# A change to a kernel

A Trainium2 kernel in raw Bass. Each change is traced through the code before it is run; then its result is given, and at the end why.

## The inputs

The reference program's inputs, by name, type and shape:

~~~text
x: float32 [4, 512, 512]
ctx_1024: float32 [4, 512, 256]
mask_BxS2_bf1: bool [4, 512]
L0_attn_Wq_w: float32 [512, 512]
L0_attn_Wq_b: float32 [512]
L0_attn_Wk_w: float32 [32, 512]
L0_attn_Wk_b: float32 [32]
L0_attn_Wv_w: float32 [32, 512]
L0_attn_Wv_b: float32 [32]
L0_xattn_Wq: float32 [128, 256]
L0_xattn_bq: float32 [128]
L0_xattn_Wk: float32 [128, 256]
L0_xattn_bk: float32 [128]
L0_ffn_gate_up_packed: int32 [2816, 64]
L0_ffn_gate_up_scales: float16 [4, 2816]
L0_ffn_down_packed: int32 [512, 176]
L0_ffn_down_scales: float16 [11, 512]
L1_attn_Wqkv_w: float32 [1536, 512]
L1_attn_Wqkv_b: float32 [1536]
L1_attn_out_w: float32 [512, 512]
L1_attn_out_b: float32 [512]
L1_xattn_Wq: float32 [512, 2048]
L1_xattn_Wk: float32 [256, 1024]
L1_xattn_Wv: float32 [256, 1024]
L1_xattn_Wo: float32 [2048, 512]
L1_ffn_Wr: float32 [32, 512]
L1_ffn_U: float32 [32, 512, 16]
L1_ffn_V: float32 [32, 16, 512]
L1_ffn_attr: float32 [32, 32]
L1_ffn_Wa: float32 [1, 32]
~~~

## The kernel

This version passes the check below. Parts that the changes do not touch are left out, as marked.

~~~python
from collections import namedtuple
from contextlib import ExitStack
import concourse.bass as bass
from concourse import mybir
P = 128
F32 = mybir.dt.float32
F32R = mybir.dt.float32r
BF16 = mybir.dt.bfloat16
F16 = mybir.dt.float16
I32 = mybir.dt.int32
U32 = mybir.dt.uint32
U8 = mybir.dt.uint8
# ... lines 13 to 15 left out
B, S, D = 4, 512, 512
QT = S // P
T = B * QT
KC = D // P
TOK = B * S
# ... lines 21 to 24 left out
class State:
    def __init__(self, nc, ctx):
        self.nc, self.ctx, self.used, self.taken, self.chain, self.links = nc, ctx, 0, [], None, 0
    def sem(self, name):
        self.used += 1
        self.taken.append(self.nc.alloc_semaphore(name=f"{name}_{self.used}"))
# ... lines 31 to 39 left out
    def sems(self, *names):
        return [self.sem(n) for n in names]
def tensors(nc, stack):
    def sb(name, shape, dt):
        return stack.enter_context(nc.sbuf_tensor(name, shape, dt))
    def ps(name, shape, dt=F32):
        return stack.enter_context(nc.psum_tensor(name, shape, dt))
# ... lines 47 to 51 left out
    st.x_in = x_in
def layer0_attention(st, *args):
    st.l0_args = args
class PairAttention:
    R = 6
    def __init__(self, st, stack, name, q_dram, k_dram, v, per_head, out, written_out=0, between=lambda place: None):
        self.written_out, self.marked_before = written_out, {}
        self.st, self.q_dram, self.k_dram, self.v, self.per_head, self.out = st, q_dram, k_dram, v, per_head, out
        self.NP = B * NH // 2
        self.STK, self.W, self.KN = 3 * HD, 2 * HD, 2 if per_head else 1
        self.add = out is st.x
        self.maxed, self.max_read, self.ms_ready, self.mrow_turned, self.mrow_ready, self.scored, self.exp_done = \
            st.sems("maxed", "max_read", "ms_ready", "mrow_turned", "mrow_ready", "scored", "exp_done")
        self.weighed, self.oT_ready, self.turned, self.o_read, self.max_hi_done, self.rden_done, self.on_done = \
            st.sems("weighed", "oT_ready", "turned", "o_read", "max_hi_done", "rden_done", "on_done")
        self.ks_made, self.constants, self.v_staged = st.sems("ks_made", "constants", "v_staged")
        self.loaded = st.sems(*(f"qk_loaded_{s}" for s in range(self.R)))
# ... lines 69 to 82 left out
        self.max_bank = [ps(f"{name}_max_bank{g}", [P, S]) for g in range(3)]
# ... lines 84 to 87 left out
    def rounds(self, eng, body):
        R, NP = self.R, self.NP
# ... lines 90 to 107 left out
        for dst, part, src in ((self.qs[s], 0, q_src[0]), (self.ks[s], 2, k_src[0])):
# ... lines 109 to 126 left out
    def maximum(self, pe, p, s, j):
        n, q = j // QT, j % QT
        if j == 0:
            pe.wait_ge(self.loaded[s], 96 // self.R * (p - s) + 96)
        if j < 3:
            reached(pe, self.mrow_ready, 2 * (p - 1) if j == 2 else 0)
            reached(pe, self.max_read, 8 * p - (1, 0, 2)[j])
        else:
            pe.wait_ge(self.max_read, 8 * p + j - 2)
        pe.matmul(self.max_bank[j % 3][:], self.qs[s][0:self.STK, n, q * P:(q + 1) * P],
                  self.ks[s][0:self.STK, n % self.KN, :], start=True, stop=True).then_inc(self.maxed, 1)
# ... lines 138 to 170 left out
    def tensor(self, pe, beside=None, before_end=None):
        R = self.R
# ... lines 173 to 272 left out
    def normalise(self, dve, p):
        dve.wait_ge(self.rden_done, p + 1)
        if self.add:
            reached(dve, self.on_done, p)
        dve.tensor_tensor(self.on[:] if self.add else self.dest(p), self.o4[:, :, :, 0:HD],
                          self.rden[:].to_broadcast([P, QT, 2, HD]), ALU.mult).then_inc(self.o_read, 1)
# ... lines 279 to 309 left out
def persistent(st):
    sb, _ = tensors(st.nc, st.ctx)
    st.x = sb("x_res", [P, T, D], F32)
    st.ident = sb("ident", [P, P], F32)
    st.ident_r = sb("ident_r", [P, P], F32R)
def features(st, stack, name):
    st.xT_hi = sb_tensor(st.nc, stack, f"{name}_xT_hi", [P, KC, TOK], F32R)
    st.xT_lo = sb_tensor(st.nc, stack, f"{name}_xT_lo", [P, KC, TOK], F32R)
def column(v):
    return v.rearrange("(p a) -> p a", a=1)
class Ring:
    def __init__(self, st, name, banks, jobs):
        self.st, self.banks, self.jobs = st, banks, jobs
        self.turned, self.hi_done, self.lo_done = st.sems(f"{name}_turned", f"{name}_hi_done", f"{name}_lo_done")
    def turn(self, pe, j):
        sources, hi, lo = self.jobs[j]
# ... lines 326 to 333 left out
    def view(self, j):
        sources, hi, lo = self.jobs[j]
# ... lines 336 to 342 left out
    def take_lo(self, dve, j):
        sources, hi, lo = self.jobs[j]
# ... lines 345 to 350 left out
class Norm:
    def __init__(self, st, stack, name, xn):
        sb, _ = tensors(st.nc, stack)
        self.st, self.name = st, name
# ... lines 355 to 368 left out
    def stats(self, dve, g, tiles):
        for t in range(tiles.start, tiles.stop):
            self.tile_stats(dve, t)
        self.combine(dve, g, tiles)
    def tile_stats(self, dve, t):
        self.last_stats = dve.bn_stats(self.bn[:, t, :], self.st.x[:, t, :])
    def combine(self, dve, g, tiles):
        self.groups[g] = tiles
        bn, mv = self.bn[:, tiles, :], self.mv[:, :, tiles]
        self.link(dve, self.last_stats)
        mean_e, m2_e, mean_o, m2_o = (bn[:, :, k] for k in (1, 2, 4, 5))
        self.link(dve, dve.tensor_tensor(mv[:, 0, :], mean_e, mean_o, ALU.add))
        self.link(dve, dve.tensor_tensor(mv[:, 5, :], mean_e, mean_o, ALU.subtract))
        self.link(dve, dve.tensor_tensor(mv[:, 6, :], m2_e, m2_o, ALU.add))
        self.link(dve, dve.tensor_tensor(mv[:, 5, :], mv[:, 5, :], mv[:, 5, :], ALU.mult))
        self.link(dve, dve.tensor_scalar(mv[:, 6, :], mv[:, 6, :], 1.0 / D, 1e-5, ALU.mult, ALU.add))
        dve.scalar_tensor_tensor(mv[:, 1, :], mv[:, 5, :], 0.25, mv[:, 6, :], ALU.mult, ALU.add)\
            .then_inc(self.var_ready, 1)
# ... lines 387 to 395 left out
    def normalise(self, dve, t):
        dve.tensor_scalar(self.xn[t % len(self.xn)], self.st.x[:, t, :], self.mv[:, 3, t:t + 1], self.mv[:, 4, t:t + 1],
                          ALU.mult, ALU.add).then_inc(self.xn_ready, 1)
class PackedWeights:
    MAG, SIGN, BASE = 7 << 22, 1 << 31, 124 << 23
    def __init__(self, st, stack, I):
        sb, _ = tensors(st.nc, stack)
# ... lines 403 to 415 left out
        self.norm = Norm(st, stack, "ffn", None)
# ... lines 417 to 427 left out
        for part in range(2):
# ... lines 429 to 431 left out
        for part, rows in enumerate(self.scale_rows):
# ... lines 433 to 442 left out
    def unpack(self, dve, c, part, pieces=range(8)):
# ... lines 444 to 472 left out
def batch_tiles(b):
    return slice(b * QT, (b + 1) * QT)
def project_and_attend(st, Wq_w, Wq_b, Wk_w, Wk_b, Wv_w, Wv_b):
    nc, x_in = st.nc, st.x_in
# ... lines 477 to 480 left out
    st.carried = ExitStack()
    with ExitStack() as under:
        wT_hi, wT_lo = (sb_tensor(nc, under, f"l0_wT_{part}", [P, KC, NW], F32R) for part in ("hi", "lo"))
    with ExitStack() as under:
        sb_tensor(nc, under, "ffn_x_under", [P, 2 * KC * NW])
        st.ffn_x = [sb_tensor(nc, under, f"ffn_xA_{part}", [P, 2, KC, S], F32R) for part in ("hi", "lo")]
    with ExitStack() as under:
        st.fa_xT1 = [sb_tensor(nc, under, f"fa_xT1_{part}", [P, KC, S], F32R) for part in ("hi", "lo")]
    later = sb_tensor(nc, st.carried, "fa_raw", [P, 2 * KC * NW])
    with ExitStack() as under:
# ... lines 491 to 493 left out
        k_hi, k_lo = (sb_tensor(nc, under, f"l0_k_{part}", [HD, S], F32R) for part in ("hi", "lo"))
        q_hi, q_lo = ([sb_tensor(nc, under, f"l0_q_{part}{f}", [P, S], F32R) for f in range(KC)]
                      for part in ("hi", "lo"))
    room = 4 * (2 * KC * TOK + 4 * S + 2 * KC * S)
    fa_ctxT = [sb_tensor(nc, st.carried, f"fa_ctxT_{part}", [P, CC, TOK], F32R) for part in ("hi", "lo")]
    fa_wT = [sb_tensor(nc, st.carried, f"fa_wT_{part}", [P, CC, 2 * P], F32R) for part in ("hi", "lo")]
    st.fa_norm = Norm(st, st.carried, "fan", None)
    gate_up_packed, gate_up_scales, down_packed, down_scales = st.ffn_args
    pk = st.packed = PackedWeights(st, st.carried, gate_up_packed.shape[0] // 2)
    st.mix_bytes = 4 * (2 * CC * 2 * P + 13 * T)
    room -= 4 * 2 * CC * TOK + st.mix_bytes + pk.bytes
    st.fa_features = fa_ctxT, fa_wT
    st.fa_raw = (later[:, 0:T * C].rearrange("p (t c) -> p t c", t=T),
                 later[:, T * C:T * C + 2 * C].rearrange("p (n c) -> p n c", n=2))
    ctx_in, fa_Wq, fa_Wk = st.fa_inputs
    with ExitStack() as stack:
        sb, _ = tensors(nc, stack)
# ... lines 511 to 514 left out
        att = PairAttention(st, stack, "l0s", q_dram, k_dram, v, False, st.x, written_out=3)
        wq = att.pT[:, 0, :, :]
        pk.scale_room = att.on[:].rearrange("p q n d -> p (q n d)").bitcast(F16), att.oT
        norm = Norm(st, stack, "l0n", [att.pT[:, 1, s, :] for s in range(QT)])
# ... lines 519 to 528 left out
        ring = Ring(st, "l0r", att.max_bank, jobs)
# ... lines 530 to 532 left out
        for b in range(B):
            for c in range(CC):
                fa_jobs.append(([fa_ctx[:, b * QT + q, c * P:(c + 1) * P] for q in range(QT)],
                                *(x[:, c, b * S:(b + 1) * S] for x in fa_ctxT)))
        fa_ring = Ring(st, "fac", att.max_bank[0:2], fa_jobs)
# ... lines 538 to 542 left out
            return 2 * t + 2 if t < KC else t + KC + 1
        AFTER = ((), (0,), (1, 2), (3,), ())
# ... lines 545 to 551 stand in the diff
        pk_loaded, pk_scales_converted, pk_scales_made, pk_consts = st.sems(
            "pk_loaded", "pk_scales_converted", "pk_scales_made", "pk_consts")
        st.unpacking = mag_in, mag_ready, sgn_ready, csc_ready, f_ready, scaled, w_ready = st.sems(
            "mag_in", "mag_ready", "sgn_ready", "csc_ready", "f_ready", "scaled", "w_ready")
        st.fa_norm.begin(None)
        q_stored = st.sems(*(f"q_stored_{f}" for f in range(KC)))
        def sync(sp, load_more):
# ... lines 559 to 573 stand in the diff
            for b in range(B):
                cols = slice(b * S, (b + 1) * S)
                sp.wait_ge(klo_done, b + 1)
                for part, tile in enumerate((k_hi, k_lo)):
                    sp.dma_start(k_dram[part, :, cols], tile[:].bitcast(F32)).then_inc(k_stored, 16)
                for f in range(KC):
                    sp.wait_ge(lo_done, b * KC + f + 1)
                    for part, tile in enumerate((q_hi, q_lo)):
# ... lines 582 to 600 left out
        def gpsimd(pool):
            pool.memset(st.ident[:], 0.0).then_inc(made, 1)
            pool.wait_ge(made, 1)
            pool.affine_select(out=st.ident[:], in_=st.ident[:], compare_op=ALU.not_equal, fill=1.0, base=0,
                               pattern=[[-1, P]], channel_multiplier=1).then_inc(made, 1)
            pool.wait_ge(made, 2)
# ... lines 607 to 610 left out
        def tensor(pe, before_end):
# ... lines 612 to 632 left out
            def turn_v(b):
                pe.wait_ge(kv_ready, b + 1)
                reached(pe, v_read, b)
                if b == 2:
                    pe.wait_ge(pk_scales_converted, 2)
                    pk.turn_scales(pe, scale_bank, st.ident)
                for q in range(QT):
                    last = pe.transpose(v_bank[:, q * 2 * HD:(q + 1) * 2 * HD], kv32[:, q * P:(q + 1) * P],
                                        st.ident[0:2 * HD, 0:2 * HD])
                last.then_inc(v_turned, 1)
            def maxima(p, tiles):
# ... lines 644 to 650 stand in the diff
                turn_x(c)
            for b in range(B - 1):
                project(b, 0)
                project(b, 1)
                turn_v(b)
# ... lines 656 to 672 left out
            pe.wait_ge(ident_r_made, 1)
# ... lines 674 to 685 left out
                    pe.wait_ge(att.max_read, 8 * att.NP)
                fa_ring.turn(pe, j)
# ... lines 688 to 693 stand in the diff
                    reached(act, q_stored[f - 1], 32 * b)
                    act.activation(q_hi[f - 1][:], src[:], ACT.Identity, bias=bias[:, f - 1:f])\
# ... lines 696 to 702 left out
            norm.root(act, 0, batch_tiles(0))
# ... lines 704 to 729 left out
        def vector(dve, before_end):
# ... lines 731 to 734 left out
            def q_low(b, f):
                dve.wait_ge(hi_done, b * KC + f + 1)
                dve.scalar_tensor_tensor(q_lo[f][:], bank[(b * NF + f + 1) % 3][:], bias[:, f:f + 1],
                                         q_hi[f][:].bitcast(F32), ALU.add, ALU.subtract).then_inc(lo_done, 1)
            def take_v(b):
# ... lines 740 to 745 left out
                dve.tensor_copy(v[:, batch_tiles(b), 0, :],
                                v_bank[:, 0:QT * 2 * HD].rearrange("p (q d) -> p q d", q=QT)[:, :, HD:])\
# ... lines 748 to 754 stand in the diff
                    if b:
                        dve.wait_ge(ring.turned, job_of(t - QT) + 1)
                    norm.normalise(dve, t)
# ... lines 758 to 760 left out
            dve.wait_ge(made, 2)
            dve.tensor_copy(st.ident_r[:], st.ident[:]).then_inc(ident_r_made, 1)
# ... lines 763 to 840 left out
        st.l0_att, st.fa_ring = att, fa_ring
    return Program(sync, gpsimd, tensor, scalar, vector)
def feature_attention(st, ctx_in, Wq, bq, Wk, bk):
    st.fa_inputs = ctx_in, Wq, Wk
    st.fa_biases = bq, bk
def mix_by_context(st, bq, bk):
    nc = st.nc
    assert S == D
    with ExitStack() as stack:
        sb, ps = tensors(nc, stack)
        (ctxT_hi, ctxT_lo), (wT_hi, wT_lo) = st.fa_features
        st.ctx_turned = nc.dram_tensor("ctx_turned", (B, P, 2, CC, S), F32).ap()
# ... lines 853 to 855 left out
        xT = [sb(f"fa_xT0_{part}", [P, KC, S], F32R) for part in ("hi", "lo")], st.fa_xT1
# ... lines 857 to 859 left out
        norm = st.fa_norm
        norm.xn = [t[:] for t in xn]
        att, context_turned, CONTEXT_JOBS = st.l0_att, st.fa_ring.lo_done, len(st.fa_ring.jobs)
        hi = [sb(f"fa_hi{n}", [P, S], F32R) for n in range(2)]
        lo = [sb(f"fa_lo{n}", [P, S], F32R) for n in range(2)]
# ... lines 865 to 905 left out
        ring = Ring(st, "far", turn, jobs)
# ... lines 907 to 1018 left out
            def normalise(b, rows):
                act.wait_ge(rden_done, b + 1)
                for q in rows:
                    act.activation(prob[b % 2][:, q, :], prob[b % 2][:, q, :], ACT.Identity,
                                   scale=rden[:, q:q + 1]).then_inc(prob_ready, 1)
# ... lines 1024 to 1070 left out
        def vector(dve):
# ... lines 1072 to 1075 left out
            def maximum(b, q):
                dve.wait_ge(scored, QT * b + q + 1)
                reached(dve, exp_done, QT * (b - 1) + q + 1)
                dve.tensor_reduce(nmax[:, q:q + 1], energy[(QT * b + q) % 3][:], AX.X, ALU.max, negate=True)\
                    .then_inc(nmax_ready, 1)
# ... lines 1081 to 1084 left out
            def normalise(b, tiles=range(QT)):
                for q in tiles:
                    if b:
                        dve.wait_ge(ring.turned, at["x", b - 1, q] + 1)
                    norm.normalise(dve, b * QT + q)
# ... lines 1090 to 1094 left out
            def add(b, t):
                dve.wait_ge(worked, out_use(b, t) + 1)
                xt = st.x[:, b * QT + t, :]
# ... lines 1098 to 1222 left out
    st.load_mix_bias, st.before_mix = load_bias, (first_projection, first_exponential, first_normalise)
    st.features_ready, st.last_added = features_ready, added
    return Program(sync, None, tensor, scalar, vector)
def packed_ffn(st, *args):
    st.ffn_args = args
class Layer1:
    NT = 3 * KC
    QK = 2 * KC
    def __init__(self, st, Wqkv_w, Wqkv_b, out_w, out_b):
        nc, self.st = st.nc, st
# ... lines 1233 to 1235 left out
        with ExitStack() as under:
            sb, _ = tensors(nc, under)
            self.wv = [sb(f"l1_wv_{part}", [P, KC, D], F32R) for part in ("hi", "lo")]
# ... lines 1239 to 1245 left out
            self.xT = [[sb(f"l1_xT_{part}{n}", [P, KC, S], F32R) for part in ("hi", "lo")] for n in range(2)]
            sb("l1_staged", [P, 2 * QT * 2 * HD + QT * 2 * HD + 2 * QT * 4 * HD], F32)
            self.wqk = [sb(f"l1_wqk_{part}", [P, KC, 2 * D], F32R) for part in ("hi", "lo")]
# ... lines 1249 to 1260 left out
        with ExitStack() as under:
            sb, _ = tensors(nc, under)
# ... lines 1263 to 1265 left out
        with ExitStack() as under:
            sb, _ = tensors(nc, under)
            sb("l1_below", [P, 4 * D + D + 12 * D + 4 * KC * D + T * D + 7 * 256 + T * D], F32)
            self.ow_raw = sb("l1_ow_raw", [P, KC, D], F32)
            self.ow = [sb(f"l1_ow_{part}", [P, KC, D], F32R) for part in ("hi", "lo")]
# ... lines 1271 to 1273 left out
        self.after = [[[] for _ in range(self.NT)] for _ in range(B)]
# ... lines 1275 to 1295 left out
        self.ring = Ring(st, "l1r", self.att.max_bank[0:2], jobs)
# ... lines 1297 to 1301 left out
        self.bias_loaded, self.v_bias_loaded, self.out_loaded = st.sems(
            "l1_bias_loaded", "l1_v_bias_loaded", "l1_out_loaded")
# ... lines 1304 to 1316 left out
        att = self.att
# ... lines 1318 to 1337 left out
    def prepare_constants(self, pool):
        att = self.att
        att.make_constants(pool)
        pool.wait_ge(self.ring.turned, self.x_turned(B - 1))
# ... lines 1342 to 1375 left out
    def tensor(self, pe, late_freed):
        att = self.att
        self.turn(pe, ("w", 0))
        self.turn(pe, ("w", 1))
        for b in range(B):
            for n in range(self.NT):
# ... lines 1382 to 1386 left out
                if b == B - 1:
                    for p, j in self.maxima_after(n):
                        att.maximum(pe, p, p, j)
        att.max_rows(pe, 0, 0)
        pe.wait_ge(att.ks_made, 1)
        def turn_out_weights(p, place):
# ... lines 1393 to 1395 left out
            if j == 0:
                pe.wait_ge(self.out_loaded, 32)
# ... lines 1398 to 1403 stand in the diff
        for b in range(B):
            for n in range(self.NT):
# ... lines 1406 to 1411 left out
                if n == (4 if b == 0 else 3) and b + 1 < B:
                    self.norm.root(act, b + 1, batch_tiles(b + 1))
                for key in self.after[b][n]:
# ... lines 1415 to 1419 left out
    def take(self, dve, b, n):
        bank = self.bank[(self.NT * b + n) % 3]
        if n < self.QK:
            if b == 0 and n == 0:
                dve.wait_ge(self.bias_loaded, 16)
# ... lines 1425 to 1433 left out
    def normalise(self, dve, b, tiles):
        for q in tiles:
            if b:
                dve.wait_ge(self.ring.turned, self.at["x", b - 1, q] + 1)
            self.norm.normalise(dve, QT * b + q)
    def vector(self, dve, add_kept, wait_added):
        att = self.att
# ... lines 1441 to 1469 left out
def four_bit_ffn(st, *layer1_args):
# ... lines 1471 to 1475 left out
    with ExitStack() as stack:
# ... lines 1477 to 1494 left out
        x_later = [sb(f"ffn_xB_{part}", [P, 2, KC, S], F32R) for part in ("hi", "lo")]
# ... lines 1496 to 1503 left out
        turned, w_hi, turn_read = st.sems("turned", "w_hi", "turn_read")
# ... lines 1505 to 1508 left out
        ring = Ring(st, "ffr", turn, x_jobs)
        norm = pk.norm
# ... lines 1511 to 1516 left out
        def xt(part, b, k):
# ... lines 1518 to 1525 left out
        with nc.Block() as block:
            @block.gpsimd
            def _(pool):
# ... lines 1529 to 1535 left out
            def _(sp):
# ... lines 1537 to 1542 left out
            def _(pe):
# ... lines 1544 to 1656 left out
            def _(act):
# ... lines 1658 to 1750 left out
            def _(dve):
# ... lines 1752 to 1778 left out
                def take_lo(c, s, n):
                    dve.wait_ge(w_hi, 3 * c + n + 1)
                    hi, lo = (x[s][:, n, :, :].rearrange("p k f -> p (k f)") for x in (gu_hi, gu_lo))
# ... lines 1782 to 1892 left out
                def normalise(b, tiles):
                    for q in tiles:
                        dve.wait_ge(ring.turned, QT * (b - 2) + q + 1)
                        norm.normalise(dve, b * QT + q)
# ... lines 1897 to 1940 left out
def sb_tensor(nc, stack, name, shape, dt=F32):
    return stack.enter_context(nc.sbuf_tensor(name, shape, dt))
class Mixture:
    def __init__(self, st, Wr, U, V, attr, Wa, out):
        nc, self.st = st.nc, st
        self.Wr, self.U, self.V, self.attr, self.Wa, self.out = Wr, U, V, attr, Wa, out
        NS, R, AD = Wr.shape[0], U.shape[2], attr.shape[1]
# ... lines 1948 to 1950 left out
        with ExitStack() as under:
            sb, _ = tensors(nc, under)
# ... lines 1953 to 1955 left out
            self.u_parts = [sb(f"mix_u_{part}", [P, KC, F], F32R) for part in ("hi", "lo")]
            after_out = [sb(f"mix_after_out{n}", [P, S], F32R) for n in range(4)]
            self.wr_parts = [sb(f"mix_wr_{part}", [P, KC, P], F32R) for part in ("hi", "lo")]
# ... lines 1959 to 1972 left out
        with ExitStack() as under:
            sb, _ = tensors(nc, under)
            sb("mix_below", [P, 2 * KC * TOK + 17 * D], F32)
            gT_hi = [sb(f"mix_gT_hi{b}", [P, S], F32R) for b in range(B)]
# ... lines 1977 to 1979 left out
            over_attr = [sb(f"mix_over_attr{n}", [P, S], F32R) for n in range(2)]
            sb("mix_smalls", [P, D], F32)
            room = [sb(f"mix_room{n}", [P, S], F32R) for n in range(2)]
            self.sc = [sb("mix_sc0", [P, QT, NS], F32)]
            self.e = sb("mix_e", [P, QT, NS], F32)
            self.g = [sb(f"mix_g{n}", [P, QT, NS], F32) for n in range(2)]
# ... lines 1986 to 1996 stand in the diff
        self.wr_in, self.u_in, self.v_in, self.attr_in = st.sems("wr_in", "u_in", "v_in", "attr_in")
        self.wr_cleared, self.made, self.spread_made, self.cleared, self.v_hi_done, self.v_lo_done = st.sems(
            "wr_cleared", "made", "spread_made", "cleared", "v_hi_split", "v_lo_split")
        self.scales_ready, self.chain, self.aw_in, self.aw_out, self.e_in, self.e_out, self.g_ready = st.sems(
            "mix_scales_ready", "mix_chain", "aw_in", "aw_out", "e_in", "e_out", "g_ready")
        self.scored, self.sc_read, self.sc_turned, self.sc_taken, self.g_turned, self.gT_hi_done, self.gT_done = st.sems(
            "mix_scored", "sc_read", "sc_turned", "sc_taken", "g_turned", "gT_hi_done", "gT_done")
        self.hu_done, self.hu_copied, self.spread_done, self.z_made, self.z_hi_done, self.z_lo_done, self.out_done, \
            self.x_ready, self.stored = st.sems("hu_done", "hu_copied", "spread_done", "z_made", "z_hi_done",
                                                "z_lo_done", "mix_out_done", "x_ready", "stored")
    def begin(self, turn_banks, sc_bank, turn_bank, hu_bank, g_bank):
        st = self.st
        jobs, self.U_at, self.X_at = [], {}, {}
        def u_job(n):
            hi, lo = (w[:].rearrange("p c (s r) -> p r s c", r=self.R)[:, 4 * n:4 * n + 4] for w in self.u_parts)
# ... lines 2012 to 2030 left out
        self.ring = Ring(st, "mixr", turn_banks, jobs)
# ... lines 2032 to 2051 left out
    def make_number(self, pool):
        pool.iota(self.number[:, 0, :], pattern=[[1, self.NS]], base=0, channel_multiplier=0,
                  allow_small_or_imprecise_dtypes=True).then_inc(self.made, 1)
# ... lines 2055 to 2095 left out
    def turn_scores(self, pe, b):
        NS = self.NS
# ... lines 2098 to 2131 left out
        for m, part in enumerate(self.gT):
# ... lines 2133 to 2201 left out
    def normalise(self, act, t):
        act.wait_ge(self.scales_ready, 1 if t < 2 * QT else t // QT)
        if t >= QT:
            act.wait_ge(self.ring.turned, self.X_at[t - QT] + 1)
        act.activation(self.xn[t % QT], self.st.x[:, t, :], ACT.Identity, bias=self.norm.mv[:, 4, t:t + 1],
                       scale=self.norm.mv[:, 3, t:t + 1]).then_inc(self.norm.xn_ready, 1)
# ... lines 2208 to 2342 left out
    def take_gates_lo(self, dve, b):
        dve.wait_ge(self.gT_hi_done, b + 1)
        hi, lo = (part[b][0:self.NS, :] for part in self.gT)
# ... lines 2346 to 2356 left out
    def add(self, dve, b, q):
        dve.wait_ge(self.out_done, b * QT + q + 1)
        xt = self.st.x[:, b * QT + q, :]
# ... lines 2360 to 2426 left out
    st.xa_args = args
def routed_mixture(st, *args):
    st.stage(attend_and_mix, *st.xa_args, *args)
def attend_and_mix(st, ctx_in, mask, Wq, Wk, Wv, Wo, *mixture_args):
    nc = st.nc
    HX = 128
    G = Wk.shape[1] // HX
    NR = Wq.shape[1] // HX // G
# ... lines 2435 to 2437 left out
    with ExitStack() as stack:
# ... lines 2439 to 2441 left out
        ao, ow, out_bias = front.ao, front.ow, front.out_bias
        with ExitStack() as under:
            over, _ = tensors(nc, under)
# ... lines 2445 to 2453 left out
        PIECE = KC // 2 * NR * HX
# ... lines 2455 to 2457 left out
        q_w = [sb(f"xa_q_w{n}", [P, KC, NR * HX], F32R) for n in range(2)]
        o_w = [sb(f"xa_o_w{n}", [P, NR, D], F32R) for n in range(2)]
        def tile(name):
            return sb(f"xa_{name}", [P, S], F32R)
        k_hi, k_lo, vT = [tile("k_hi0")], [tile("k_lo0")], sb("xa_vT", [P, S], F32)
# ... lines 2463 to 2470 stand in the diff
        pT_hi = sb("xa_pT_hi", [P, QT - 1, S], F32R)
# ... lines 2472 to 2480 left out
        mask_in, mask_ready, maximum_next, rounding_next, raw_in_0, raw_in_1, split, weighed_first = st.sems(
            "mask_in", "mask_ready", "maximum_next", "rounding_next", "raw_in_0", "raw_in_1", "split", "weighed_first")
        k_done, k_hi_done, k_lo_done, vT_done, vT_copied, v_done, v_hi_done, v_lo_done, q_done, q_hi_done, \
            q_lo_done = st.sems("k_done", "k_hi_done", "k_lo_done", "vT_done", "vT_copied", "v_done", "v_hi_done",
                                "v_lo_done", "q_done", "q_hi_done", "q_lo_done")
        scored, maxed, exp_done, clamped, inverted, turned, pT_hi_done, pT_lo_done, weighed, o_hi_done, o_lo_done, \
            out_done, added = st.sems("scored", "maxed", "exp_done", "clamped", "inverted", "turned", "pT_hi_done",
                                      "pT_lo_done", "weighed", "o_hi_done", "o_lo_done", "out_done", "added")
        a_turned, a_hi_done, a_lo_done, op_done, op_read, biased, scales_ready = st.sems(
            "a_turned", "a_hi_done", "a_lo_done", "op_done", "op_read", "biased", "scales_ready")
        ctx_in = st.sems("ctx_in_0", "ctx_in_1", "ctx_in_later")
        norm.begin(xn)
        mixture.begin([bank_b, bank_a], s_bank[0], s_bank[1], t_bank, [o_bank, out_bank])
        ring = Ring(st, "xar", [o_bank, out_bank],
                    [([xn[t % QT][:, c * P:(c + 1) * P] for c in range(KC)],
                      *(x[:, :, t * P:(t + 1) * P] for x in (st.xT_hi, st.xT_lo))) for t in range(T)])
# ... lines 2497 to 2519 left out
        with nc.Block() as block:
            @block.sync
            def _(sp):
                def load(g, pieces=range(PIECES)):
                    for i in pieces:
# ... lines 2525 to 2537 left out
                        else:
                            sp.dma_start(raw[n][:], Wo[bass.ds((g * NR + i - 3) * HX, HX), :]).then_inc(raw_in[n], 16)
# ... lines 2540 to 2553 left out
                with sp.Fori(1, G) as g:
# ... lines 2555 to 2558 left out
            @block.gpsimd
            def _(pool):
# ... lines 2561 to 2569 stand in the diff
                            reached(pool, k_done, B * g)
                            reached(pool, vT_done, B * g)
                        elif i < 3:
                            parts = [w[:, (i - 1) * KC // 2:i * KC // 2, :].rearrange("p c f -> p (c f)")
                                     for w in q_w]
                            reached(pool, q_done, NR * B * g)
                        else:
                            parts = [w[:, i - 3, :] for w in o_w]
                            reached(pool, out_done, QT * (NR * B * g - NR + i - 2) if not is_first(g) else 0)
                        rounded(pool, parts[0], raw[n][:]).then_inc(split, 1)
# ... lines 2580 to 2589 stand in the diff
                pool.wait_ge(vT_done, NU)
                mixture.make_number(pool)
# ... lines 2592 to 2595 left out
                pool.wait_ge(weighed, NR * (NU - 1))
                mixture.round_spread(pool)
                pool.wait_ge(mixture.ring.turned, mixture.U_at[3] + 1)
                mixture.clear(pool, mixture.gT[0])
                pool.wait_ge(scored, units_q * NU - QT)
                mixture.clear(pool, mixture.gT[1][0:2])
# ... lines 2602 to 2605 left out
                pool.wait_ge(turned, units_q * NU)
                for c in range(3):
                    mixture.rest_values(pool, c)
                pool.wait_ge(weighed, NR * NU)
# ... lines 2610 to 2613 left out
            def _(pe):
# ... lines 2615 to 2640 left out
                def turn_v(u):
                    pe.wait_ge(vT_copied, u + 1)
                    for q in range(QT):
                        last = pe.transpose(bank_b[:, q * HX:(q + 1) * HX], vT[:, q * P:(q + 1) * P], st.ident[:])
                    last.then_inc(v_done, 1)
                def project_q(u, r, m0, m1):
                    cols = bass.ds(u % B * S, S)
                    pairs = [(w[:, c, r * HX:(r + 1) * HX], x[:, c, cols]) for c in range(KC)
                             for w, x in ((q_w[0], st.xT_hi), (q_w[0], st.xT_lo), (q_w[1], st.xT_hi))]
                    if m0 == 0:
                        pe.wait_ge(split, u // B * (2 * PIECES) + 6)
                        pe.wait_ge(ring.lo_done, QT * (u + 1) if isinstance(u, int) and u < B else T)
                        if r == 0:
                            pe.wait_ge(k_lo_done, u + 1)
                            reached(pe, q_lo_done, 2 * u)
                        else:
                            pe.wait_ge(k_lo_done, NU if is_last(u) else u + 2)
                    for m in range(m0, m1):
                        last = pe.matmul(bank_a[:], *pairs[m], start=(m == 0), stop=(m == 3 * KC - 1))
                    if m1 == 3 * KC:
                        last.then_inc(q_done, 1)
# ... lines 2662 to 2700 left out
                def unit(u, s):
                    for r in range(NR):
# ... lines 2703 to 2708 left out
                        def next_q(m0, m1):
                            if r == 0:
                                project_q(u, 1, m0, m1)
                            else:
                                project_q(u + 1, 0, m0, m1)
# ... lines 2714 to 2720 left out
                        if r == 0:
# ... lines 2722 to 2739 left out
                            if is_last(u):
                                pe.wait_ge(q_lo_done, NR * NU)
# ... lines 2742 to 2759 left out
                            mixture.turn_x(pe, 1)
                            weigh(u, s, r, 2)
# ... lines 2762 to 2772 stand in the diff
                            turn_probabilities(u, r, 2)
# ... lines 2774 to 2785 left out
                for t in range(T):
                    if t + 1 < T:
                        turn_a(t + 1)
# ... lines 2789 to 2800 stand in the diff
                mixture.tensor(pe, lambda q: project_out(NR * NU - 1, 1, q), (added, QT * NR * NU))
            @block.scalar
            def _(act):
# ... lines 2804 to 2807 left out
                def normalise(t):
                    if t % QT == 0:
                        act.wait_ge(scales_ready, t // QT + 1)
                    reached(act, ring.turned, t - QT + 1)
                    act.activation(xn[t % QT], st.x[:, t, :], ACT.Identity, bias=norm.mv[:, 4, t:t + 1],
                                   scale=norm.mv[:, 3, t:t + 1]).then_inc(norm.xn_ready, 1)
# ... lines 2814 to 2821 left out
                def take_v(u, s):
                    act.wait_ge(v_done, u + 1)
                    reached(act, weighed, NR * (u - 1))
                    act.activation(v_hi[s][:], bank_b[:], ACT.Copy).then_inc(v_hi_done, 1)
                def take_q(u, r):
                    n = NR * u + r
                    act.wait_ge(q_done, n + 1)
                    reached(act, scored, QT * (n - 1))
                    act.activation(q_hi[r][:], bank_a[:], ACT.Copy).then_inc(q_hi_done, 1)
                def take_pT(u, r, kt):
                    n = NR * u + r
                    act.wait_ge(turned, QT * n + kt + 1)
# ... lines 2834 to 2904 left out
                for t in range(T):
                    if t + 1 < T:
                        take_a(t + 1)
# ... lines 2908 to 2913 stand in the diff
                        for q in range(2):
                            normalise(t // QT * QT - QT + 2 * (t % QT) + q)
                    for x_tile in turned_after(t):
                        ring.take_hi(act, x_tile)
# ... lines 2918 to 2926 stand in the diff
                mixture.scalar(act)
            @block.vector
            def _(dve):
                def take_lo(hi_done, count, lo, bank, hi, lo_done):
                    dve.wait_ge(hi_done, count)
                    dve.tensor_tensor(lo, bank, hi.bitcast(F32), ALU.subtract).then_inc(lo_done, 1)
                def take_k(u, s):
                    take_lo(k_hi_done, u + 1, k_lo[s][:], bank_a[:], k_hi[s][:], k_lo_done)
                def take_v(u, s):
                    take_lo(v_hi_done, u + 1, v_lo[s][:], bank_b[:], v_hi[s][:], v_lo_done)
                def take_q(u, r):
                    take_lo(q_hi_done, NR * u + r + 1, q_lo[r][:], bank_a[:], q_hi[r][:], q_lo_done)
                def maximum(u, r, q):
                    n = NR * u + r
                    dve.wait_ge(scored, QT * n + q + 1)
                    reached(dve, turned, QT * n)
                    dve.wait_ge(mask_ready, u + 1)
                    dve.sem_inc(maximum_next, 1)
                    dve.tensor_tensor_reduce(prob[:, q, :], s_bank[q % 2][:], mask_bias[:], -scale, -LOW * 1e-5,
                                             ALU.add, ALU.min, nmax[:, q:q + 1]).then_inc(maxed, 1)
# ... lines 2947 to 2956 left out
                def add_projected(t):
                    dve.wait_ge(biased, t + 1)
                    dve.wait_ge(op_done, t + 1)
                    xt = st.x[:, t, :]
                    dve.tensor_tensor(xt, s_bank[t % 2][:], xt, ALU.add).then_inc(op_read, 1)
                    dve.wait_ge(op_read, t + 1)
                    norm.tile_stats(dve, t)
                def scales(b):
                    norm.scales(dve, b)
                    dve.sem_inc(scales_ready, 1)
                def add(n, r, q):
                    dve.wait_ge(out_done, QT * n + q + 1)
                    xt = st.x[:, bass.ds(n // NR % B * QT + q, 1), :].rearrange("p a d -> p (a d)")
                    dve.scalar_tensor_tensor(xt, out_bank[:], den[:, r, 2, q:q + 1], xt, ALU.mult, ALU.add)\
                        .then_inc(added, 1)
                def unit(u, s):
                    for r in range(NR):
# ... lines 2974 to 3000 left out
                        if r == 0:
# ... lines 3002 to 3015 left out
                            maximum(u, 1, 1)
                        elif is_last(u):
# ... lines 3018 to 3024 left out
                            mixture.take_x_lo(dve, 0)
# ... lines 3026 to 3033 stand in the diff
                            take_pT(u, r, 2)
# ... lines 3035 to 3037 left out
                            maximum(u + 1, 0, 0)
                            maximum(u + 1, 0, 1)
                        if before_last(u):
                            mixture.norm.tile_stats(dve, 4 * r + 2)
                            mixture.norm.tile_stats(dve, 4 * r + 3)
                        take_lo(o_hi_done, n + 1, o_lo[:], o_bank[:], o_hi[:], o_lo_done)
                        dve.wait_ge(inverted, n + 1)
                        if is_last(u) and r == 1:
                            mixture.norm.tile_stats(dve, 9)
                            mixture.norm.tile_stats(dve, 10)
# ... lines 3048 to 3054 left out
                for t in range(T):
                    if t + 1 < T:
# ... lines 3057 to 3065 stand in the diff
                        ring.take_lo(dve, x_tile)
# ... lines 3067 to 3077 stand in the diff
                    dve.wait_ge(added, QT * (NR * NU - 1) + q + 1)
                mixture.vector(dve, add_attended)
# ... lines 3080 to 3089 left out
        st = State(nc, ctx)
# ... lines 3091 to 3098 left out
def kernel(**inputs):
# ... lines 3100 to 3105 left out
    for name in _INS:
        a = _np.ascontiguousarray(inputs[name])
        arrays[f"in_{name}_dram"] = a
        args.append(nc.dram_tensor(f"in_{name}_dram", a.shape, _mybir.dt.from_np(a.dtype), kind="ExternalInput").ap())
    for i, (shape, dtype) in enumerate(_OUTS):
        dt = _mybir.dt.from_np(_np.dtype(dtype))
        args.append(nc.dram_tensor(f"out_{i}_dram", shape, dt, kind="ExternalOutput").ap())
# ... lines 3113 to 3115 left out
~~~

## The check

Each version is built for the chip and then run in the instruction-level simulator with its race detector on. The run must end, and the outputs must be finite and agree with the reference within bounds. A version can fail by a data race, a semaphore race, a deadlock, NaN or inf, wrong values, a read of memory that it has not written, or a refusal by the build. The simulator fills memory that was never written with NaN and refuses most reads of bytes that still belong to an earlier tile.

## Change 1, to the kernel above

~~~diff
--- before.py
+++ after.py
@@ -545,7 +545,8 @@
         def last_job(b):
             return job_of(b * QT + QT - 1)
         x_loaded = st.sems(*(f"x_loaded_{b}" for b in range(B)))
-        w_loaded, made, ident_r_made = st.sems("w_loaded", "ident_made", "ident_r_made")
+        w_loaded, bias_loaded, x_half_loaded, made, ident_r_made = st.sems(
+            "w_loaded", "bias_loaded", "x_half_loaded", "ident_made", "ident_r_made")
         projected, kv_ready, klo_done, hi_done, lo_done, v_turned, v_read = st.sems(
             "projected", "kv_ready", "klo_done", "hi_done", "lo_done", "v_turned", "v_read")
         k_stored, fa_loaded = st.sems("k_stored", "fa_loaded")
@@ -559,15 +560,18 @@
             def load_x(b):
                 sp.dma_start(st.x[:, batch_tiles(b), :], x_in[b].rearrange("(q p) d -> p q d", p=P))\
                     .then_inc(x_loaded[b], 16)
-            load_x(0)
+            half = S // 2
+            for n, loaded in enumerate((x_loaded[0], x_half_loaded)):
+                sp.dma_start(st.x[:, n * QT // 2:(n + 1) * QT // 2, :],
+                             x_in[0, n * half:(n + 1) * half].rearrange("(q p) d -> p q d", p=P)).then_inc(loaded, 16)
             sp.dma_start(wkv[0:HD, :], Wk_w).then_inc(w_loaded, 16)
             sp.dma_start(wkv[HD:2 * HD, :], Wv_w).then_inc(w_loaded, 16)
             sp.dma_start(wq, Wq_w.rearrange("(f p) d -> p f d", p=P)).then_inc(w_loaded, 16)
             sp.dma_start(bias[:, 0:KC], Wq_b.rearrange("(f p) -> p f", p=P), allow_slow_non_contiguous=True)\
-                .then_inc(w_loaded, 16)
+                .then_inc(bias_loaded, 16)
             for n, w in enumerate((Wk_b, Wv_b)):
                 sp.dma_start(bias[n * HD:(n + 1) * HD, KC:NF], column(w), allow_slow_non_contiguous=True)\
-                    .then_inc(w_loaded, 16)
+                    .then_inc(bias_loaded, 16)
             for b in range(1, B):
                 load_x(b)
             pk.load_scales(sp, gate_up_scales, down_scales, pk_loaded)
@@ -644,7 +648,7 @@
                 for j in tiles:
                     att.maximum(pe, p, p, j)
             pe.wait_ge(made, 2)
-            pe.wait_ge(w_loaded, 16 * 6)
+            pe.wait_ge(w_loaded, 16 * 3)
             ring.turn(pe, 0)
             for c in range(KC):
                 ring.turn(pe, 2 * c + 1)
@@ -688,6 +692,8 @@
             att.tensor(pe, turn_context, before_end)
         def scalar(act, before_end):
             def take(b, f):
+                if b == 0 and f == 0:
+                    act.wait_ge(bias_loaded, 16 * 3)
                 act.wait_ge(projected, b * NF + f + 1)
                 src = bank[(b * NF + f) % 3]
                 if f:
@@ -748,7 +754,11 @@
                     .then_inc(v_read, 1)
             def prepare(b):
                 dve.wait_ge(x_loaded[b], 16)
-                norm.stats(dve, b, batch_tiles(b))
+                for t in range(b * QT, (b + 1) * QT):
+                    if t == QT // 2:
+                        dve.wait_ge(x_half_loaded, 16)
+                    norm.tile_stats(dve, t)
+                norm.combine(dve, b, batch_tiles(b))
             def normalise(b):
                 norm.scales(dve, b)
                 for t in range(b * QT, (b + 1) * QT):
@@ -1398,6 +1408,8 @@
                 pe.wait_ge(att.max_read, 8 * att.NP)
             self.out_ring.turn(pe, j)
         att.tensor(pe, turn_out_weights)
+        for _ in range(4):
+            pe.matmul(att.max_bank[2][:], self.st.ident_r[:], self.ow[0][:, 0, :], start=True, stop=True)
     def scalar(self, act):
         att = self.att
         act.wait_ge(self.bias_loaded, 16)
@@ -1986,11 +1998,11 @@
             room += [None] + [sb(f"mix_room{n}", [P, S], F32R) for n in range(3, 22)]
             sb("mix_room_end", [P, 32], F32)
             self.sc.append(sb("mix_sc1", [P, QT, NS], F32))
-        self.spread_r = room[4]
-        self.gT = gT_hi, [room[6], room[8], after_out[0], after_out[1]]
-        self.v_hi, self.v_lo = [room[n] for n in (0, 1, 7, 9)], room[11:15]
+        self.spread_r = room[6]
+        self.gT = gT_hi, [room[4], room[5], after_out[0], after_out[1]]
+        self.v_hi, self.v_lo = [room[n] for n in (0, 1, 8, 9)], room[11:15]
         self.z_hi = room[15:19], z_hi_1
-        self.z_lo = room[19:22] + [room[10]], [room[3], room[5]] + over_attr
+        self.z_lo = room[19:22] + [room[10]], [room[3], room[7]] + over_attr
         self.hu, self.z = ([self.v_raw[:, 2 * m + n, :] for n in range(2)] for m in range(2))
         self.norm.begin(self.xn)
         self.links = 0
@@ -2463,8 +2475,13 @@
         ctxT = sb("xa_ctxT", [P, B, 2, CC, S], F32R)
         k_hi.append(tile("k_hi1"))
         k_lo.append(tile("k_lo1"))
-        v_hi, v_lo = ([tile(f"v_{part}{n}") for n in range(2)] for part in ("hi", "lo"))
-        q_hi, q_lo = ([tile(f"q_{part}{n}") for n in range(NR)] for part in ("hi", "lo"))
+        v_hi = [tile(f"v_hi{n}") for n in range(2)]
+        q_hi, q_lo = [tile("q_hi0")], [tile("q_lo0")]
+        v_lo = [tile(f"v_lo{n}") for n in range(2)]
+        for n in range(1, NR):
+            q_hi.append(tile(f"q_hi{n}"))
+        for n in range(1, NR):
+            q_lo.append(tile(f"q_lo{n}"))
         nmax = sb("xa_nmax", [P, 2 * QT], F32)
         den = sb("xa_den", [P, NR, 3, QT], F32)
         prob = sb("xa_prob", [P, QT, S], F32)
@@ -2561,9 +2578,11 @@
                 def rounded(eng, hi, raw):
                     eng.sem_inc(rounding_next, 1)
                     return eng.tensor_copy(hi, raw)
-                def split_weights(g):
+                def split_weights(g, after={}):
                     loaded = ((64 * g + 32, 0), (32 * g + 16, 1), (64 * g + 48, 0), (32 * g + 32, 1), (64 * g + 64, 0))
                     for i, (count, n) in enumerate(loaded):
+                        if i in after:
+                            pool.wait_ge(scales_ready, after[i])
                         pool.wait_ge(raw_in[n], count)
                         if i == 0:
                             parts = [w[:].rearrange("p n c f -> p (n c f)") for w in kv_w]
@@ -2580,10 +2599,14 @@
                         pool.wait_ge(split, 2 * (g * PIECES + i) + 1)
                         pool.tensor_tensor(parts[1], raw[n][:], parts[0].bitcast(F32), ALU.subtract)\
                             .then_inc(split, 1)
-                with pool.Fori(0, T) as t:
-                    xt = st.x[:, bass.ds(t, 1), :].rearrange("p a d -> p (a d)")
-                    pool.tensor_tensor(xt, xt, out_bias[:], ALU.add).then_inc(biased, 1)
-                split_weights(0)
+                def add_bias(t0, t1):
+                    with pool.Fori(t0, t1) as t:
+                        xt = st.x[:, bass.ds(t, 1), :].rearrange("p a d -> p (a d)")
+                        pool.tensor_tensor(xt, xt, out_bias[:], ALU.add).then_inc(biased, 1)
+                add_bias(0, T - QT)
+                pool.wait_ge(scales_ready, 1)
+                add_bias(T - QT, T)
+                split_weights(0, {2: 2, 4: 3})
                 with pool.Fori(1, G) as g:
                     split_weights(g)
                 units_q = QT * NR
@@ -2762,11 +2785,11 @@
                         else:
                             next_q(0, 3)
                             out(0)
-                            next_q(3, 8)
+                            next_q(3, 9)
                             out(1)
-                            next_q(8, 12)
+                            next_q(9, 12)
+                            turn_v(u + 1)
                             out(2)
-                            turn_v(u + 1)
                             turn_probabilities(u, r, 0)
                             turn_probabilities(u, r, 1)
                             out(3)
@@ -2789,12 +2812,14 @@
                     else:
                         project_k(0)
                         project_vT(0)
+                        project_q(0, 0, 0, 12)
                     product(t)
                     for x_tile in turned_after(t):
                         turn_x(x_tile)
                 turn_v(0)
-                project_q(0, 0, 0, 12)
+                pe.wait_ge(op_read, T - 1)
                 score(0, 0, 0, 0)
+                pe.wait_ge(op_read, T)
                 score(0, 0, 0, 1)
                 units(pe, unit)
                 pe.wait_ge(maxed, QT * NR * NU)
@@ -2908,6 +2933,7 @@
                     else:
                         take_k(0, 0)
                         take_vT(0)
+                        take_q(0, 0)
                     if t % QT == 0 and t:
                         norm.root(act, t // QT - 1, batch_tiles(t // QT - 1))
                     if t % QT < 2 and t >= QT:
@@ -2918,9 +2944,6 @@
                 take_v(0, 0)
                 norm.root(act, B - 1, batch_tiles(B - 1))
                 act.activation(nmax[:, QT:QT + 1], st.ident[:, 0:1], ACT.Exp)
-                take_q(0, 0)
-                for t in range(T - QT, T):
-                    normalise(t)
                 exponential(0, 0, 0)
                 exponential(0, 0, 1)
                 units(act, unit)
@@ -3026,8 +3049,8 @@
                             mixture.finish_attributes(dve)
                             mixture.take_x_lo(dve, 1)
                         else:
+                            take_q(u + 1, 0)
                             add_last(2)
-                            take_q(u + 1, 0)
                             take_pT(u, r, 0)
                             take_v(u + 1, 1 - s)
                             take_pT(u, r, 1)
@@ -3057,9 +3080,12 @@
                         take_a(t + 1)
                     else:
                         take_k(0, 0)
+                        take_q(0, 0)
                     if t % QT == 0 and t:
                         scales(t // QT - 1)
                     add_projected(t)
+                    if t == T - 1:
+                        maximum(0, 0, 0)
                     if t % QT == QT - 1:
                         norm.combine(dve, t // QT, batch_tiles(t // QT))
                     for x_tile in turned_after(t):
@@ -3067,11 +3093,12 @@
                     if t == 0:
                         dve.wait_ge(mask_in, 16)
                         bias_of(0)
+                maximum(0, 0, 1)
                 take_v(0, 0)
                 scales(B - 1)
-                take_q(0, 0)
-                maximum(0, 0, 0)
-                maximum(0, 0, 1)
+                dve.wait_ge(ring.turned, T - QT)
+                for t in range(T - QT, T):
+                    norm.normalise(dve, t)
                 units(dve, unit)
                 def add_attended(q):
                     add(NR * NU - 1, 1, q)
~~~

### Trace

1. The hunks in order.
 - Layer 0 semaphores: `bias_loaded` and `x_half_loaded` are added.
 - Layer 0 `sync`: batch 0 of `st.x` is loaded as tiles 0:2 and 2:4; the bias DMAs leave `w_loaded`.
 - PE waits `w_loaded` for 48 instead of 96. ACT `take(0, 0)` waits `bias_loaded` for 48.
 - DVE `prepare`: per-tile stats, a wait at t == 2, then `combine`.
 - Layer 1 `tensor`: four extra matmuls into `att.max_bank[2]`, reading `ident_r` and `ow[0][:, 0, :]`.
 - Mixture: `room` tiles 4 to 8 are reassigned.
 - Attention: the v and q tiles are allocated in another order.
 - Pool: bias adds run in two loops, and `scales_ready` waits pace the splitting.
 - PE unit: `next_q` pieces change, and `turn_v(u + 1)` precedes `out(2)`.
 - Prologue: `project_q(0, 0)` and its takes move before the last product; `op_read` waits are added; maxima move earlier; the last four normalisations go from ACT to DVE.
 - DVE unit: `take_q(u + 1, 0)` precedes `add_last(2)`.

2. Layer 0 loads. QT = 4, so n = 0 gives tiles 0:2 from rows 0:256 and n = 1 gives tiles 2:4 from rows 256:512; shapes agree. DVE reads tiles 0 and 1 after `x_loaded[0]` reaches 16, and tiles 2 and 3 after `x_half_loaded` reaches 16. Each semaphore covers one DMA, so 16 means landed. For b = 1, t runs 4 to 7 and never equals 2. The later `norm.normalise` is on DVE too. The `combine` call links `self.last_stats`, which is tile 3, exactly as `stats` did. Closed.

3. Weights and bias. Three DMAs remain on `w_loaded`: two for `wkv`, one for `wq`. The wait for `16 * 3` is the complete total. Could DVE read `bias` early? `q_low` waits `hi_done`, incremented by ACT after its own `bias_loaded` wait in `take(0, 0)`, and that wait is for all three bias DMAs. Closed for the printed readers.

4. The four matmuls. Operands are F32R [128,128] and [128,512], and the output is one 2 KiB bank: legal. Is another engine still reading `max_bank[2]`? `pe.wait_ge(att.max_read, 8 * att.NP)` in `turn_out_weights` covers every maximum. The bank is also tied to `mrow_ready` through `maximum` at j == 2; scoring the last pair needs those rows, so PE should have waited for them. The visible Layer 1 ring uses `max_bank[0:2]`; the banks of `out_ring` are left out.

5. Is `ow[0][:, 0, :]` written by then? It is filled by the `out_ring` takes. If job c fills chunk c, as the `fac` jobs do, and the ring has two banks, turning job 3 needs job 1 read out, so job 0 is complete. Both the job layout and `Ring.turn` are left out. This stays a residual risk. The read has no increment, but PE later reads `ow` in the output products, and the Trainium skill's TensorE page states that MATMULs complete in program order, so the release of `ow` covers it.

6. Tile order against `room`. Old order after `k_lo1`: v_hi0, v_hi1, v_lo0, v_lo1, q_hi0, q_hi1, q_lo0, q_lo1. New: v_hi0, v_hi1, q_hi0, q_lo0, v_lo0, v_lo1, q_hi1, q_lo1. Each is 2 KiB. The Pool waits give the mapping: `round_spread` waits `weighed` for NR * (NU - 1), which frees a slot-0 v tile; clearing `gT[1][0:2]` waits `scored` for `units_q * NU - QT`, which frees the r = 0 q tiles. Old rooms 4, 6, 8 fit v_lo0, q_hi0, q_lo0, so room 3 is v_hi1.
 New: room 4 = q_hi0, 5 = q_lo0, 6 = v_lo0, 7 = v_lo1, 8 = q_hi1, 9 = q_lo1. Then `spread_r` = 6 is v_lo0; gT low = 4, 5 is q_hi0, q_lo0; `v_hi` = 8, 9 is q_hi1, q_lo1; `z_lo` = 3, 7 is v_hi1, v_lo1. Every user keeps its former tenant. Closed under that mapping.

7. Pool pacing. `add_bias(0, 12)` gives `biased` 12. The wait for `scales_ready` 1 is met by DVE at t = 4, which needs `biased` of 4 only. Then `biased` reaches 16. Piece 2 waits 2 (DVE at t = 8) and piece 4 waits 3 (t = 12); both need only `biased` already posted. `project_q(0, 0)` waits `split` 6, given by pieces 0, 1 and 2. PE at t = 15 has already issued products 0 to 14, so `scales_ready` can reach 3. No cycle.

8. Prologue at t = 15. PE: project_k, project_vT, project_q, product(15). `project_q` waits `k_lo_done` 1 and `ring.lo_done` 4. ACT runs take_k, take_vT, take_q; DVE runs take_k, take_q, then `add_projected(15)`. Each wait is met by something earlier in the other queues. `bank_a` is rewritten only after `k_lo_done`. Closed.

9. Score banks. `add_projected` reads `s_bank[t % 2]`. Score 0 into bank 0 needs t = 14 read: `op_read` 15 = T - 1. Score 1 into bank 1 needs `op_read` 16 = T. Both waits are present.

10. Does `maximum(0, 0, 0)` before `ring.take_lo` deadlock? PE must finish `turn_x` for `turned_after(15)` before scoring. With two ring banks, one or two tiles there only need tiles taken by t = 14; three would hang. ACT normalises 8, 9 at t = 12 and 10, 11 at t = 13, leaving four tiles over t = 12 to 15, so at most two at t = 15 is likely. The list itself is left out. `maximum(0, 0, 1)` waits `scored` 2, whose `op_read` 16 is already posted.

11. Last normalisation. DVE waits `ring.turned` 12, so xn[0..3], used by tiles 8 to 11, are free. `xn_ready` now has two incrementing engines, but `ring.turned` 12 implies that PE consumed ACT's twelve increments, so DVE's four are ordered after. Scales followed at once by `norm.normalise` on DVE is the form used in layer 0. ACT's `root(B - 1)` follows `take_v(0, 0)`, and DVE issued `combine(3)` earlier. No cycle.

12. Early writes over front tiles. `q_hi0` and `q_lo0` are now written before product(15); what the front keeps there is left out. The move ahead of `v_lo` places them closer to the k tiles. `v_lo0` is written after `v_done`, hence after every product. The writes to `prob` follow `scored`, also after every product. Only the q pair remains unproved.

13. Unit order. PE issues next_q(9, 12), turn_v, out(2). DVE `take_q` needs only `q_done`, which needs out(1) and earlier adds. `turn_v` needs `vT_copied`, already needed before `turn_probabilities(u, r, 0)`. The pieces 0-3, 3-9, 9-12 cover all twelve products. Closed as far as printed.

14. Weighing. No printed line yields a failure. The riskiest new access is the read of `ow[0][:, 0, :]` with the write to `max_bank[2]`, closed for the bank by `pe.wait_ge(att.max_read, 8 * att.NP)` together with the wait for `mrow_ready` before the last pair's scores, and for `ow` only through the ring's bank reuse. Next come the early `q_hi0` write and the early maximum. The matched renumbering of tiles and rooms supports a forecast of a pass; a data race would be the likeliest alternative.

Verdict before the run: it passes the check (chance of passing: 79 in 100).

### Result

The version passed the check. It also gave the right result on a Trainium2 chip.

## Why change 1 passed

A near version failed with a data race:

~~~text
RaceCondition: Single-core race (core 0)
WRITE(mix_room4) without proper synchronization with prior op READ(xa_q_hi0) which is PE instruction #10026, but this WRITE is only synchronized with PE instructions through #10024.
Prior Instruction I-14399 :  PE Matmult out=[dt.float32@xa_s_bank0_set:[[512, 128], [1, 512]]] in=[dt.float32r@xa_k_lo1_set:[[512, 128], [1, 512]], dt.float32r@xa_q_hi0_set+256:[[512, 128], [1, 128]]] start_tensor_calc=False stop_tensor_calc=False tile_size=(128, 128) tile_position=(0, 0) 
[cut]
~~~

From that version to this one:

~~~diff
--- before.py
+++ after.py
@@ -1999,9 +1999,9 @@
             sb("mix_room_end", [P, 32], F32)
             self.sc.append(sb("mix_sc1", [P, QT, NS], F32))
-        self.spread_r = room[4]
-        self.gT = gT_hi, [room[6], room[8], after_out[0], after_out[1]]
-        self.v_hi, self.v_lo = [room[n] for n in (0, 1, 7, 9)], room[11:15]
+        self.spread_r = room[6]
+        self.gT = gT_hi, [room[4], room[5], after_out[0], after_out[1]]
+        self.v_hi, self.v_lo = [room[n] for n in (0, 1, 8, 9)], room[11:15]
         self.z_hi = room[15:19], z_hi_1
-        self.z_lo = room[19:22] + [room[10]], [room[3], room[5]] + over_attr
+        self.z_lo = room[19:22] + [room[10]], [room[3], room[7]] + over_attr
         self.hu, self.z = ([self.v_raw[:, 2 * m + n, :] for n in range(2)] for m in range(2))
         self.norm.begin(self.xn)
~~~

The easiest break was the new tile order in attention without a matching renumbering of `room`. The mixture's tiles reuse the SBUF bytes of the attention tiles, and each early mixture write is released by a wait that frees one particular tenant. The Pool engine runs `pool.wait_ge(weighed, NR * (NU - 1))` before `mixture.round_spread(pool)`. That count frees a v tile that earlier units used, but it does not cover all of the last unit's r = 0 scores.

The near version kept `self.spread_r = room[4]`, and its message reports WRITE(mix_room4) against READ(xa_q_hi0) by a Matmult into `xa_s_bank0`. So room 4 overlaps `q_hi0`. The write is ordered with PE only through #10024, while the read is #10026. The writer is not printed; `round_spread` is likely.

This version uses `self.spread_r = room[6]`, likely `v_lo0`. It gives room 4 and 5 to `self.gT`, whose clearing waits for `pool.wait_ge(scored, units_q * NU - QT)`. That count includes the last unit's four r = 0 scores, so the `q_hi0` read is complete. `v_hi` and `z_lo` move likewise, to rooms 8 and 7. The deciding rule, that an overwrite must be ordered after the last read of the same bytes, comes from the message.

The trace in hindsight. Step 6 decided it: it found the overlap and that every user keeps its former tenant, and the message confirms room 4 as `q_hi0`. Step 13 is false in "DVE `take_q` needs only `q_done`": the DVE one waits for `q_hi_done`, while ACT's `take_q` waits for `q_done` and `scored`. Its conclusion stands. Steps 5, 10 and 12 rested on left-out lines: the filling of `ow`, the list from `turned_after(15)`, and the early `q_hi0` and `q_lo0` writes. The pass settles all three for the simulator, and the right result on the chip agrees. The other tenants in step 6 were inferred from waits, and only room 4 is named by a run.

To carry over. When tiles whose bytes a later stage reuses are allocated in another order, map each overlaid tile to its new tenant and check that the wait before its first write covers that tenant's last read.
